# A change to a kernel

A Trainium2 kernel in raw Bass. Each change is traced through the code before it is run; then its result is given, and at the end why.

## The inputs

From the reference program:

~~~python
kernel_name = 'mk_xattn_seq_d2_seqx_r2_0ebb34'
~~~

The reference program's inputs, by name, type and shape:

~~~text
x: float32 [4, 2048, 512]
ctx_1024: float32 [4, 77, 512]
L0_xattn_Wq: float32 [512, 512]
L0_xattn_Wk: float32 [512, 512]
L0_xattn_Wv: float32 [512, 512]
L0_xattn_gamma_x: float32 [512]
L0_xattn_beta_x: float32 [512]
L0_xattn_gamma_f: float32 [512]
L0_xattn_beta_f: float32 [512]
L1_xattn_W_qkv: float32 [1536, 512]
L1_xattn_b_qkv: float32 [1536]
L1_xattn_W_o: float32 [512, 512]
L1_xattn_b_o: float32 [512]
L1_xattn_ln_gamma: float32 [512]
L1_xattn_ln_beta: float32 [512]
~~~

## The kernel

This version passes the check below. Parts that the changes do not touch are left out, as marked.

~~~python
from contextlib import ExitStack
import numpy as np
import concourse.bass as bass
from concourse import mybir
F32 = mybir.dt.float32
F32R = mybir.dt.float32r
F16 = mybir.dt.float16
ALU = mybir.AluOpType
ACT = mybir.ActivationFunctionType
AX = mybir.AxisListType
P = 128
HI, LO = 0, 1
# ... lines 13 to 15 left out
        self.first, self.middle, self.last, self.blocks = first, middle, last, blocks
    def done(self, m, item):
        if isinstance(m, int) and m == 0:
            return self.first.index(item) + 1
        if isinstance(m, int) and m == self.blocks - 1:
            return len(self.first) + len(self.middle) * (m - 1) + self.last.index(item) + 1
        return m * len(self.middle) + (len(self.first) - len(self.middle) + self.middle.index(item) + 1)
    def before(self, m, item):
        n = self.done(m, item) - 1
        return None if isinstance(n, int) and n == 0 else n
def build(nc, x, ctx_in, ctxT_in, wq0, wk0, wv0, gx, bx, gf, bf, w1T, bq1, bk1, bv1, woT, bo, lng, lnb, out):
    B, T, D = x.shape
    C = ctx_in.shape[1]
    H = 16
    HD = D // H
    KC = D // P
    TILES = 4
    ROWS = TILES * P
    BLOCKS = B * T // ROWS
    PER_BATCH = T // ROWS
    UNITS = 2 * TILES
    GH = P // HD
    GK = GH * C
# ... lines 39 to 41 left out
    VW = HD + 1
    EPS = 1e-5
    SCALE = 1.0 / float(np.sqrt(np.float32(HD)))
    BC = B * C
    spans = []
    slot = 0
    for j in range(CH):
        a, b = P * j // C, min(-(-min(P * (j + 1), UK) // C), UK // C)
        spans.append((a, b, slot))
# ... lines 51 to 79 stand in the diff
            return ctx.enter_context(nc.sbuf_tensor(name, shape, dt))
        def sem(name):
            return ctx.enter_context(nc.semaphore(name))
        scores = ctx.enter_context(nc.psum_tensor("scores", [P, 2, 2, 512], F32))
        turned = ctx.enter_context(nc.psum_tensor("turned", [P, 2, 512], F32))
        heads_out = ctx.enter_context(nc.psum_tensor("heads_out", [P, 512], F32))
        misc = ctx.enter_context(nc.psum_tensor("misc", [P, 512], F32))
        ident = sb("ident", [P, P])
# ... lines 88 to 90 left out
        w_o = [sb(f"w_o_{i}", [P, KC, D], F32R) for i in range(2)]
        k_all = [sb(f"k_all{l}", [P, B, 2, H // GH, C], F16) for l in range(2)]
        v_all = [sb(f"v_all{l}", [P, B, 2, 2 * SLOTS, VW], F16) for l in range(2)]
        k_now = [sb(f"k_now{l}", [P, 2, H // GH, GK], F16) for l in range(2)]
        v_now = [sb(f"v_now{l}", [P, 2, 2 * SLOTS, VW], F16) for l in range(2)]
        cols = sb("cols", [P, 10, KC])
        GX, BX, GF, BF, BQ, BK, BQ0, BKS, ZERO = range(9)
        rows_bc = sb("rows_bc", [P, 3, D])
        xin = sb("xin", [P, TILES, D])
        zc = sb("zc", [P, TILES, D])
        x1 = sb("x1", [P, TILES, D])
        x1b = sb("x1b", [P, TILES, D])
        xT = [sb(f"xT{i}", [P, KC, ROWS], F32R) for i in range(2)]
        cT = [sb(f"cT{i}", [P, KC, ROWS], F32R) for i in range(2)]
        q_all = sb("q_all", [P, 4 * KC * ROWS], F16)
        qT = [[q_all[:, (2 * l + i) * KC * ROWS:(2 * l + i + 1) * KC * ROWS].rearrange("p (k r) -> p k r", k=KC)
               for i in range(2)] for l in range(2)]
        prob = [sb(f"prob{i}", [P, UP]) for i in range(2)]
        probT = [[sb(f"probT{i}{s}", [P, UP], F16) for s in range(2)] for i in range(2)]
        top = sb("top", [P, 2, 8])
        rden = sb("rden", [P, 2, 8])
        stat = sb("stat", [P, TILES, 6])
        mv = sb("mv", [P, TILES, 2])
        rstd = sb("rstd", [P, TILES])
# ... lines 115 to 124 stand in the diff
        s_misc = sem("misc_made")
        s_high = sem("high_taken")
        s_low = sem("low_taken")
        s_scores = sem("scores_made")
        s_top = sem("top_found")
# ... lines 130 to 132 left out
        s_phigh = sem("prob_high")
        s_plow = sem("prob_low")
        s_pv = sem("heads_made")
        s_rden = sem("denominator_inverted")
        s_norm = sem("heads_normed")
        s_x1 = sem("x1_made")
        s_x1b = sem("x1_biased")
        s_stat = sem("stats_made")
        s_z = sem("z_made")
# ... lines 142 to 147 stand in the diff
        s_ctxT = sem("turned_context_loaded")
        s_cols = sem("columns_loaded")
        s_rows = sem("broadcast_rows_loaded")
        s_wraw = [sem(f"raw_weights_loaded{i}") for i in range(2)]
        s_clear = sem("cleared")
# ... lines 153 to 155 left out
        s_cturn = sem("context_turned")
# ... lines 157 to 162 left out
        s_klow = sem("keys_low")
# ... lines 164 to 168 left out
        s_place = sem("values_placed")
        s_crs = sem("context_rstd_steps")
# ... lines 171 to 180 left out
        x_v = x.rearrange("b (n p) d -> (b n) p d", p=P)
# ... lines 182 to 185 left out
        jobs = [(wview(wk0), None, wkv), (wview(wv0), None, wkv), (w1v[1], None, wkv), (w1v[2], None, wkv),
                (wview(wq0), GX, w_q0), (w1v[0], None, w_q1), (wview(woT), None, w_o)]
        def vnow(l, i, half, s, n):
            return v_now[l][:, i, half * SLOTS + s:half * SLOTS + s + n, :]
        block = ctx.enter_context(nc.Block())
        places = []
        for half in range(2):
            for j, (a, b, s) in enumerate(spans):
# ... lines 194 to 199 stand in the diff
                sp.dma_start(craw[0:C, b, :], ctx_in[b]).then_inc(s_ctx, 16)
            for c, src in enumerate((gx, bx, gf, bf, bq1, bk1)):
                sp.dma_start(cols[:, c, :], src).then_inc(s_cols, 16)
            for n in range(2):
                sp.dma_start(w_raw[n][:], jobs[n][0]).then_inc(s_wraw[n], 16)
            sp.dma_start(bv_bc[:], bv1.partition_broadcast(P)).then_inc(s_rows, 16)
            for c, src in enumerate((bo, lng, lnb)):
                sp.dma_start(rows_bc[:, c, :], src.partition_broadcast(P)).then_inc(s_rows, 16)
# ... lines 208 to 213 left out
            sp.dma_start(fnT[:], ctxT_in.rearrange("(k p) n -> p k n", p=P)).then_inc(s_ctxT, 16)
            def place(l):
                sp.wait_ge(s_vhigh, B * (l + 1))
                sp.wait_ge(s_vlow, B * (l + 1))
                for half, h, s, a, b, p0 in places:
                    sp.dma_start(v_all[l][p0:p0 + b - a, :, :, half * SLOTS + s, :].rearrange("p b i v -> p (b i) v"),
                                 vst[a:b, :, half * (H // 2) + h, :]).then_inc(s_place, 16)
            def raw(n):
# ... lines 222 to 250 stand in the diff
                sp.wait_ge(s_stored[t], 16 * BLOCKS)
        @block.gpsimd
        def _(pool):
            pool.memset(ones[:], 1.0).then_inc(s_id, 1)
            pool.wait_ge(s_id, 1)
            pool.affine_select(out=ident[:], in_=ones[:], compare_op=ALU.is_equal, fill=0.0, base=0,
                               pattern=[[-1, P]], channel_multiplier=1).then_inc(s_id, 1)
            for l in range(2):
                pool.memset(v_all[l][:], 0.0).then_inc(s_clear, 1)
                pool.memset(k_now[l][:], 0.0).then_inc(s_clear, 1)
            ones_at = vst[0:C, :, :, HD].rearrange("p (b i) h -> p b i h", i=2)
            pool.memset(ones_at[:, :, HI, :], 1.0).then_inc(s_clear, 1)
            pool.memset(ones_at[:, :, LO, :], 0.0).then_inc(s_clear, 1)
            for i in range(2):
# ... lines 265 to 295 stand in the diff
            def bias_x1(m, t, earlier):
                pool.wait_ge(s_x1, m * TILES + (t + 1))
                if earlier:
# ... lines 299 to 331 stand in the diff
            n = 0
            for k in range(KC):
                for a, b in ((HI, HI), (HI, LO), (LO, HI)):
                    mm = pe.matmul(dst, w[a][:, k, g * P:(g + 1) * P], act[b][:, k, :],
                                   start=(n == 0), stop=(n == 3 * KC - 1))
                    n += 1
            return mm
        @block.tensor
        def _(pe):
# ... lines 341 to 375 left out
            for g in range(KC):
                for k in range(KC):
                    mm = pe.matmul(misc[:, g:g + 1], w_raw[0][:, k, g * P:(g + 1) * P], cols[:, BX, k:k + 1],
                                   start=(k == 0), stop=(k == KC - 1))
            mm.then_inc(s_bias0, 1)
            pe.wait_ge(s_bq0, 1)
# ... lines 382 to 412 stand in the diff
                    for r, (i, j) in enumerate(((HI, HI), (HI, LO), (LO, HI))):
                        mm = pe.matmul(scores[:, half, g, 0:GK], q[i][:, 2 * half + g, t * P:(t + 1) * P],
                                       k_now[layer][:, j, 2 * half + g, :], start=(r == 0), stop=(r == 2))
                mm.then_inc(s_scores, 1)
            def turn_prob(m, layer, u):
                n = unit(m, layer, u)
# ... lines 419 to 424 stand in the diff
                        mm.then_inc(s_turned, 1)
            def weigh_values(m, layer, u):
                n = unit(m, layer, u)
                if not (isinstance(m, int) and m == 0 and layer == 0 and u == 0):
                    pe.wait_ge(s_norm, n - 1)
                half, y = u % 2, heads_out
                pt = probT
                for c, (a, b, s) in enumerate(spans):
                    if c in (0, 3):
                        pe.wait_ge(s_plow, 2 * n - (1 if c == 0 else 0))
                    for i, j in ((HI, HI), (HI, LO), (LO, HI)):
                        mm = pe.matmul(y[:, a * VW:b * VW], pt[i][u % 2][:, c * P:(c + 1) * P],
                                       vnow(layer, j, half, s, b - a),
# ... lines 438 to 476 stand in the diff
            for l in range(2):
                for g in range(KC):
                    act.wait_ge(s_kfull, KC * l + g + 1)
                    act.activation(k_all[l][:, :, HI, g, :], kf[:].rearrange("p (b c) -> p b c", b=B),
                                   ACT.Copy).then_inc(s_khigh, 1)
                for b in range(B):
                    act.wait_ge(s_vfull, B * l + b + 1)
                    if l and not b:
                        act.wait_ge(s_place, 16 * len(places))
                    act.activation(vst[0:C, 2 * b + HI, :, 0:HD], vf[0:C, :].rearrange("p (h d) -> p h d", h=H),
# ... lines 487 to 499 stand in the diff
                act.activation(p, p, ACT.Exp).then_inc(s_exp, 1)
            def prob_high(m, layer, u):
# ... lines 502 to 531 stand in the diff
            for b in range(B):
                dve.bn_stats(stat[0:C, b, :], craw[0:C, b, :]).then_inc(s_cstat, 1)
                dve.wait_ge(s_cstat, 2 * b + 1)
                dve.bn_aggr(mv[0:C, b, :], stat[0:C, b, :]).then_inc(s_cstat, 1)
            dve.wait_ge(s_cols, 16 * 6)
            for k in range(KC):
                dve.wait_ge(s_cturn, k + 1)
                dve.tensor_scalar(fnT[:, k, :], misc[:, 0:BC], cols[:, GF, k:k + 1], cols[:, BF, k:k + 1],
# ... lines 540 to 600 left out
            dve.wait_ge(s_bias0, 1)
            dve.tensor_copy(cols[:, BQ0, :], misc[:, 0:KC]).then_inc(s_bq0, 1)
            split_weights(5)
# ... lines 604 to 624 stand in the diff
                else:
                    dve.tensor_tensor(dst, src, high.bitcast(F32), ALU.subtract).then_inc(s_low, 1)
            def x_stats(m, t):
                n = m * (2 * TILES) + 2 * t
                dve.wait_ge(s_x[t], 16 * m + 16)
                if not (isinstance(m, int) and m == 0):
                    dve.wait_ge(s_z, (m - 1) * TILES + (t + 1))
                dve.bn_stats(stat[:, t, :], xin[:, t, :]).then_inc(s_stat, 1)
# ... lines 633 to 644 stand in the diff
                dve.tensor_tensor(prob[u % 2][:, 0:UK].rearrange("p (g h c) -> p g h c", g=2, c=C), s,
                                  mx.unsqueeze(3).to_broadcast([P, 2, GH, C]),
                                  ALU.subtract).then_inc(s_sub, 1)
            def prob_low(m, layer, u):
                for part, (a, b) in enumerate(((0, 3 * P), (3 * P, UP))):
# ... lines 650 to 717 stand in the diff
           L1_xattn_ln_gamma, L1_xattn_ln_beta):
    import concourse.bacc as bacc
    from concourse.bass_utils import run_bass_kernel_spmd
# ... lines 721 to 742 left out
~~~

## The check

Each version is built for the chip and then run in the instruction-level simulator with its race detector on. The run must end, and the outputs must be finite and agree with the reference within bounds. A version can fail by a data race, a semaphore race, a deadlock, NaN or inf, wrong values, a read of memory that it has not written, or a refusal by the build. The simulator fills memory that was never written with NaN and refuses most reads of bytes that still belong to an earlier tile.

## Change 1, to the kernel above

~~~diff
--- before.py
+++ after.py
@@ -51,29 +51,35 @@
         slot += b - a
     SLOTS = slot
     RENEWALS = GH + 1
-    def items(*names):
-        return [(n[:-1], int(n[-1])) for n in names]
-    head = items("zT0", "zT1", "zT2", "zT3", "qa0", "qa1", "qa2", "qa3")
-    attn0_plain = {2: ["xT0"], 4: ["xT1"], 6: ["xT2"]}
-    attn0_full = {0: ["cT0", "cT1"], 1: ["cT2", "cT3"], 2: ["wo0"], 3: ["wo1", "xT0"], 4: ["wo2"],
-                  5: ["xT1"], 6: [], 7: ["xT2"]}
-    tail0_plain = items("xT3", "qb0", "qb1", "qb2", "qb3")
-    tail0_full = items("wo3", "xT3", "qb0", "qb1", "qb2", "qb3")
-    attn0_plain = {u: items(*attn0_plain.get(u, [])) for u in range(UNITS)}
-    attn0_full = {u: items(*attn0_full.get(u, [])) for u in range(UNITS)}
-    attn1_full = {u: [head[u]] for u in range(UNITS)}
-    attn1_last = {u: [] for u in range(UNITS)}
-    end = items("cT0", "cT1", "cT2", "cT3", "wo0", "wo1", "wo2", "wo3")
+    def items(names):
+        return [(n[:-1], int(n[-1])) for n in names.split()]
+    def plan(a, b):
+        return {u: (items(a.get(u, "")), items(b.get(u, ""))) for u in range(UNITS)}
+    head = items("zT0 zT1 zT2 zT3 qa0 qa1 qa2 qa3")
+    plan0_first = plan({}, {3: "xT0", 5: "xT1", 7: "xT2"})
+    plan0 = plan({0: "cT0", 1: "cT2"}, {0: "cT1", 1: "cT3", 2: "wo0", 3: "xT0", 4: "wo1", 5: "xT1", 7: "xT2"})
+    gap_first = items("xT3 qb0 qb1 qb2 qb3")
+    gap = items("wo2 xT3 wo3 qb0 qb1 qb2 qb3")
+    plan1 = plan({0: "zT0", 1: "zT2"}, {0: "zT1", 1: "zT3", 2: "qa0", 3: "qa1", 4: "qa2", 5: "qa3"})
+    plan1_last = plan({}, {})
+    end = items("cT0 cT1 cT2 cT3 wo0 wo1 wo2 wo3")
     def flat(d):
-        return [i for u in range(UNITS) for i in d[u]]
-    first = [("a" + n, t) for n, t in head] + flat(attn0_plain) + tail0_plain + flat(attn1_full)
-    middle = flat(attn0_full) + tail0_full + flat(attn1_full)
-    last = flat(attn0_full) + tail0_full + flat(attn1_last) + [("e" + n, t) for n, t in end]
+        return [i for u in range(UNITS) for part in d[u] for i in part]
+    first = [("a" + n, t) for n, t in head] + flat(plan0_first) + gap_first + flat(plan1)
+    middle = flat(plan0) + gap + flat(plan1)
+    last = flat(plan0) + gap + flat(plan1_last) + [("e" + n, t) for n, t in end]
     no_wo = lambda l: [i for i in l if not i[0].endswith("wo")]
     MISC = Order(first, middle, last, BLOCKS)
     SPLIT = Order(no_wo(first), no_wo(middle), no_wo(last), BLOCKS)
     def unit(m, layer, u):
         return m * (2 * UNITS) + (layer * UNITS + u + 1)
+    def is_first(m):
+        return isinstance(m, int) and m == 0
+    def is_last(m):
+        return isinstance(m, int) and m == BLOCKS - 1
+    def plans(m):
+        return (plan0_first if is_first(m) else plan0, gap_first if is_first(m) else gap,
+                plan1_last if is_last(m) else plan1)
     ctx = ExitStack()
     with ctx:
         def sb(name, shape, dt=F32):
@@ -115,10 +121,12 @@
         stat2 = sb("stat2", [P, TILES, 6])
         mv2 = sb("mv2", [P, TILES, 2])
         eps = sb("eps", [P, 1])
-        idle_pool = sb("idle_pool", [P, 1])
+        zero = sb("zero", [P, 1])
         idle_dve = sb("idle_dve", [P, 1])
         minus_half = sb("minus_half", [P, 1])
         rstd2 = sb("rstd2", [P, TILES])
+        shift = sb("shift", [P, TILES])
+        shift2 = sb("shift2", [P, TILES])
         s_w = sem("weights_loaded")
         s_x = [sem(f"x_loaded{t}") for t in range(TILES)]
         s_stored = [sem(f"stored{t}") for t in range(TILES)]
@@ -142,6 +150,7 @@
         s_stat2 = sem("last_stats_made")
         s_rs = sem("rstd_steps")
         s_rs2 = sem("last_rstd_steps")
+        s_applied = sem("last_norm_applied")
         s_fin = sem("result_steps")
         s_kv = [sem(f"kv_now_ready{l}") for l in range(2)]
         s_ctx = sem("context_loaded")
@@ -194,6 +203,9 @@
                 for h in range(a, b):
                     lo, hi = max(h * C, P * j), min((h + 1) * C, P * (j + 1))
                     places.append((half, h, s + h - a, lo - h * C, hi - h * C, lo - P * j))
+        def bank_of(item, prefix=""):
+            turned_bank = {} if prefix else {("wo", 2): 0, ("wo", 3): 1, ("qb", 0): 0, ("qb", 2): 1}
+            return turned[:, turned_bank[item], :] if item in turned_bank else misc[:]
         @block.sync
         def _(sp):
             for b in range(B):
@@ -222,29 +234,32 @@
                 sp.wait_ge(s_wsplit, 2 * (n - 1))
                 sp.dma_start(w_raw[n % 2][:], jobs[n][0]).then_inc(s_wraw[n % 2], 16)
             raw(3)
-            sp.wait_ge(s_clear, 10)
+            sp.wait_ge(s_clear, 11)
             place(0)
             raw(4)
             raw(5)
             sp.wait_ge(s_bias0, 1)
             raw(6)
             place(1)
-            def loads_and_stores(m, more, earlier):
-                for t in range(TILES):
-                    if more:
-                        sp.wait_ge(s_x1, m * TILES + (t + 1))
-                        sp.dma_start(xin[:, t, :], x_v[bass.ds(m * TILES + (TILES + t), 1)].squeeze(0)
-                                     if not isinstance(m, int) else x_v[m * TILES + TILES + t]).then_inc(s_x[t], 16)
-                    if earlier:
+            def load(m, t):
+                sp.wait_ge(s_x1, (m - 1) * TILES + (t + 1))
+                src = x_v[m * TILES + t] if isinstance(m, int) else x_v[bass.ds(m * TILES + t, 1)].squeeze(0)
+                sp.dma_start(xin[:, t, :], src).then_inc(s_x[t], 16)
+            def loads_and_stores(m):
+                for what, t in ((load, 0), (store, 0), (load, 1), (store, 1), (load, 2), (load, 3), (store, 2),
+                                (store, 3)):
+                    if what is load and not is_last(m):
+                        load(m + 1, t)
+                    if what is store and not is_first(m):
                         store(m - 1, t)
             def store(m, t):
-                sp.wait_ge(s_fin, m * (3 * TILES) + 3 * (t + 1))
+                sp.wait_ge(s_fin, m * (2 * TILES) + 2 * (t + 1))
                 dst = out_v[m * TILES + t] if isinstance(m, int) else out_v[bass.ds(m * TILES + t, 1)].squeeze(0)
                 sp.dma_start(dst, x1b[:, t, :]).then_inc(s_stored[t], 16)
-            loads_and_stores(0, True, False)
+            loads_and_stores(0)
             with sp.Fori(1, BLOCKS - 1) as m:
-                loads_and_stores(m, True, True)
-            loads_and_stores(BLOCKS - 1, False, True)
+                loads_and_stores(m)
+            loads_and_stores(BLOCKS - 1)
             for t in range(TILES):
                 store(BLOCKS - 1, t)
             for t in range(TILES):
@@ -265,31 +280,29 @@
                 pool.memset(prob[i][:, UK:UP], 0.0).then_inc(s_clear, 1)
             pool.memset(minus_half[:], -0.5).then_inc(s_clear, 1)
             pool.memset(eps[:], EPS).then_inc(s_clear, 1)
-            pool.wait_ge(s_clear, 10)
-            def carry_wait():
-                pool.tensor_tensor(idle_pool[:], minus_half[:], minus_half[:], ALU.add)
-            def inverse_deviation(dst, var, n, signal, before):
-                pool.tensor_tensor(dst, var, eps[0:n, :], ALU.add).then_inc(signal, 1)
+            pool.memset(zero[:], 0.0).then_inc(s_clear, 1)
+            pool.wait_ge(s_clear, 11)
+            def inverse_deviation(dst, stats, n, signal, before):
+                pool.tensor_tensor(dst, stats[:, 1:2], eps[0:n, :], ALU.add).then_inc(signal, 1)
                 pool.wait_ge(signal, before + 1)
                 pool.tensor_tensor(dst, dst, minus_half[0:n, :], ALU.pow).then_inc(signal, 1)
                 pool.wait_ge(signal, before + 2)
-                carry_wait()
             for b in range(B):
                 pool.wait_ge(s_cstat, 2 * (b + 1))
-                inverse_deviation(rstd[0:C, b:b + 1], mv[0:C, b, 1:2], C, s_crs, 2 * b)
+                inverse_deviation(rstd[0:C, b:b + 1], mv[0:C, b, :], C, s_crs, 2 * b)
                 pool.tensor_scalar(zc[0:C, b, :], craw[0:C, b, :], mv[0:C, b, 0:1], rstd[0:C, b:b + 1],
                                    ALU.subtract, ALU.mult).then_inc(s_cz, 1)
-            def normalise(m, t):
-                if isinstance(m, int) and m == 1:
-                    pool.wait_ge(s_misc, MISC.done(0, ("azT", t)))
-                elif not isinstance(m, int) or m:
-                    pool.wait_ge(s_misc, MISC.done(m - 1, ("cT", t)))
+            def norm_columns(stats, r, sh, t, signal, before):
+                inverse_deviation(r[:, t:t + 1], stats[:, t, :], P, signal, before)
+                pool.tensor_tensor(sh[:, t:t + 1], stats[:, t, 0:1], r[:, t:t + 1], ALU.mult).then_inc(signal, 1)
+                pool.wait_ge(signal, before + 3)
+                pool.tensor_tensor(sh[:, t:t + 1], zero[:], sh[:, t:t + 1], ALU.subtract).then_inc(signal, 1)
+            def x_columns(m, t):
                 pool.wait_ge(s_stat, m * (2 * TILES) + 2 * (t + 1))
-                inverse_deviation(rstd[:, t:t + 1], mv[:, t, 1:2], P, s_rs, m * (2 * TILES) + 2 * t)
-                if isinstance(m, int) and m == 0:
-                    pool.wait_ge(s_cturn, KC)
-                pool.tensor_scalar(zc[:, t, :], xin[:, t, :], mv[:, t, 0:1], rstd[:, t:t + 1],
-                                   ALU.subtract, ALU.mult).then_inc(s_z, 1)
+                norm_columns(mv, rstd, shift, t, s_rs, m * (4 * TILES) + 4 * t)
+            def last_columns(m, t):
+                pool.wait_ge(s_stat2, m * (2 * TILES) + 2 * (t + 1))
+                norm_columns(mv2, rstd2, shift2, t, s_rs2, m * (4 * TILES) + 4 * t)
             def add_x(m, t):
                 pool.wait_ge(s_norm, unit(m, 0, 2 * t + 1))
                 pool.tensor_tensor(x1[:, t, :], x1[:, t, :], xin[:, t, :], ALU.add).then_inc(s_x1, 1)
@@ -299,33 +312,38 @@
                     pool.wait_ge(s_stored[t], 16 * m)
                 pool.tensor_tensor(x1b[:, t, :], x1[:, t, :], rows_bc[:, 0, :], ALU.add).then_inc(s_x1b, 1)
             def finish(m, t):
-                pool.wait_ge(s_stat2, m * (2 * TILES) + 2 * (t + 1))
-                inverse_deviation(rstd2[:, t:t + 1], mv2[:, t, 1:2], P, s_rs2, m * (2 * TILES) + 2 * t)
-                n = m * (3 * TILES) + 3 * t
+                n = m * (2 * TILES) + 2 * t
                 r = x1b[:, t, :]
-                pool.tensor_scalar(r, r, mv2[:, t, 0:1], rstd2[:, t:t + 1], ALU.subtract, ALU.mult).then_inc(s_fin, 1)
+                pool.wait_ge(s_applied, m * TILES + (t + 1))
+                pool.tensor_tensor(r, r, rows_bc[:, 1, :], ALU.mult).then_inc(s_fin, 1)
                 pool.wait_ge(s_fin, n + 1)
-                pool.tensor_tensor(r, r, rows_bc[:, 1, :], ALU.mult).then_inc(s_fin, 1)
-                pool.wait_ge(s_fin, n + 2)
                 pool.tensor_tensor(r, r, rows_bc[:, 2, :], ALU.add).then_inc(s_fin, 1)
             for t in range(TILES):
-                normalise(0, t)
-            def one(m, more, earlier):
-                order = ([("x", 0), ("f", 0), ("f", 1), ("x", 1), ("f", 2), ("x", 2), ("x", 3), ("f", 3)]
-                         if earlier else [("x", t) for t in range(TILES)])
-                for what, t in order:
-                    if what == "x":
-                        add_x(m, t)
-                    else:
+                x_columns(0, t)
+            def one(m):
+                before = [] if is_first(m) else [(last_columns, 0), (finish, 0), (last_columns, 1), (finish, 1)]
+                add_x(m, 0)
+                for n in range(1, TILES - 1):
+                    for f, t in before[2 * n - 2:2 * n]:
+                        f(m - 1, t)
+                    add_x(m, n)
+                add_x(m, TILES - 1)
+                for t in range(TILES):
+                    if not is_first(m) and t in (0, 2):
+                        last_columns(m - 1, 2 + t // 2)
+                    if not is_last(m):
+                        x_columns(m + 1, t)
+                for t in (2, 3):
+                    if not is_first(m):
                         finish(m - 1, t)
                 for t in range(TILES):
-                    if more:
-                        normalise(m + 1, t)
-                    bias_x1(m, t, earlier)
-            one(0, True, False)
+                    bias_x1(m, t, not is_first(m))
+            one(0)
             with pool.Fori(1, BLOCKS - 1) as m:
-                one(m, True, True)
-            one(BLOCKS - 1, False, True)
+                one(m)
+            one(BLOCKS - 1)
+            for t in range(TILES):
+                last_columns(BLOCKS - 1, t)
             for t in range(TILES):
                 finish(BLOCKS - 1, t)
         def project(pe, dst, w, act, g):
@@ -382,31 +400,57 @@
             pe.wait_ge(s_wsplit, 2 * len(jobs))
             turns = {"zT": (zc, s_z), "xT": (x1, s_x1), "cT": (zc, s_norm)}
             projections = {"qa": (w_q0, xT), "qb": (w_q1, xT)}
-            def do_misc(m, item, count_m, order_item):
+            def free_bank(m, item, prefix=""):
+                if item[0] == "qb" or item == ("wo", 3) and not prefix:
+                    last_of = {0: ("xT", 3), 1: ("xT", 3), 2: ("xT", 3) if is_first(m) else ("wo", 3),
+                               3: ("qb", 1)}
+                    return None if item[0] == "wo" else MISC.done(m, last_of[item[1]])
+                if item == ("xT", 3) and not is_first(m):
+                    return MISC.done(m, ("xT", 2))
+                if item == ("wo", 2) and not prefix:
+                    return None
+                return MISC.before(m, (prefix + item[0], item[1]))
+            def do_misc(m, item, prefix=""):
                 kind, t = item
-                free = MISC.before(count_m, order_item)
+                bank = bank_of(item, prefix)
+                free = free_bank(m, item, prefix)
                 if free is not None:
                     pe.wait_ge(s_low, free)
+                elif kind == "wo":
+                    pe.wait_ge(s_plow, 2 * unit(m, 0, UNITS - 1))
                 if kind in turns:
                     src, ready = turns[kind]
-                    pe.wait_ge(ready, unit(m, 1, 2 * t + 1) if kind == "cT" else m * TILES + (t + 1))
+                    if kind == "cT":
+                        pe.wait_ge(ready, unit(m if prefix else m - 1, 1, 2 * t + 1))
+                    elif kind == "zT" and not prefix:
+                        pe.wait_ge(ready, m * TILES + (TILES + t + 1))
+                    else:
+                        pe.wait_ge(ready, m * TILES + (t + 1))
                     for k in range(KC):
-                        mm = pe.transpose(misc[:, k * P:(k + 1) * P], src[:, t, k * P:(k + 1) * P], ident[:])
+                        mm = pe.transpose(bank[:, k * P:(k + 1) * P], src[:, t, k * P:(k + 1) * P], ident[:])
                 elif kind in projections:
                     w, act = projections[kind]
-                    mm = project(pe, misc[:], w, act, t)
+                    mm = project(pe, bank, w, act, t)
                 else:
                     n = 0
                     for k in range(KC):
                         for i, j in ((HI, HI), (HI, LO), (LO, HI)):
-                            mm = pe.matmul(misc[:], cT[i][:, k, t * P:(t + 1) * P], w_o[j][:, k, :],
+                            mm = pe.matmul(bank, cT[i][:, k, t * P:(t + 1) * P], w_o[j][:, k, :],
                                            start=(n == 0), stop=(n == 3 * KC - 1))
                             n += 1
                 mm.then_inc(s_misc, 1)
             def make_scores(m, layer, u):
                 t, half = u // 2, u % 2
                 n = unit(m, layer, u)
-                if not (isinstance(m, int) and m == 0 and layer == 0 and u < 2):
+                if u < 2:
+                    if layer:
+                        pe.wait_ge(s_low, MISC.done(m, ("qb", 2 * u + 1)))
+                    else:
+                        pe.wait_ge(s_low, MISC.done(0, ("aqa", 2 * u + 1)) if is_first(m) else
+                                   MISC.done(m - 1, ("qa", 2 * u + 1)))
+                    if u == 0:
+                        pe.wait_ge(s_kv[layer], m * RENEWALS + RENEWALS)
+                if not (is_first(m) and layer == 0 and u < 2):
                     pe.wait_ge(s_sub, n - 2)
                 q = qT[layer]
                 for g in range(2):
@@ -419,6 +463,8 @@
                 pe.wait_ge(s_exp, n)
                 if not (isinstance(m, int) and m == 0 and layer == 0 and u == 0):
                     pe.wait_ge(s_plow, 2 * n - 2)
+                if layer == 1 and u == 0:
+                    pe.wait_ge(s_low, MISC.done(m, ("qb", 2)))
                 for c in range(CH):
                     mm = pe.transpose(turned[:, c // 3, c % 3 * P:(c % 3 + 1) * P], prob[u % 2][:, c * P:(c + 1) * P], ident[:])
                     if c in (2, CH - 1):
@@ -438,39 +484,51 @@
                                        start=(c == 0 and i == HI and j == HI),
                                        stop=(c == CH - 1 and i == LO), skip_group_check=True)
                 mm.then_inc(s_pv, 1)
-            def attend(m, layer, plan, count_m):
-                pe.wait_ge(s_kv[layer], m * RENEWALS + RENEWALS)
-                make_scores(m, layer, 0)
-                make_scores(m, layer, 1)
+            for item in head:
+                do_misc(0, item, "a")
+            make_scores(0, 0, 0)
+            make_scores(0, 0, 1)
+            def attend(m, layer, steps, earlier):
                 for u in range(UNITS):
+                    at_a, at_b = steps[u]
                     turn_prob(m, layer, u)
+                    for item in at_a:
+                        do_misc(m, item)
+                    if u:
+                        weigh_values(m, layer, u - 1)
+                    elif earlier:
+                        weigh_values(m - 1, 1, UNITS - 1)
+                    if layer == 1 and u == 0:
+                        make_scores(m, 1, 1)
                     if u + 2 < UNITS:
                         make_scores(m, layer, u + 2)
-                    for item in plan[u]:
-                        src_m = m - 1 if item[0] in ("cT", "wo") else m + 1 if item[0] in ("zT", "qa") else m
-                        do_misc(src_m, item, m, item)
-                    weigh_values(m, layer, u)
-            for item in head:
-                do_misc(0, item, 0, ("a" + item[0], item[1]))
-            def one(m, plan0, tail, plan1):
-                pe.wait_ge(s_low, MISC.done(0, ("aqa", KC - 1)) if isinstance(m, int) and m == 0
-                           else MISC.done(m - 1, ("qa", KC - 1)))
-                attend(m, 0, plan0, m)
-                for item in tail:
-                    do_misc(m - 1 if item[0] == "wo" else m, item, m, item)
-                pe.wait_ge(s_low, MISC.done(m, ("qb", KC - 1)))
-                attend(m, 1, plan1, m)
-            one(0, attn0_plain, tail0_plain, attn1_full)
+                    elif layer == 1 and not is_last(m):
+                        make_scores(m + 1, 0, u + 2 - UNITS)
+                    for item in at_b:
+                        do_misc(m, item)
+            def one(m):
+                steps0, between, steps1 = plans(m)
+                attend(m, 0, steps0, not is_first(m))
+                weigh_values(m, 0, UNITS - 1)
+                for item in between:
+                    if item == ("qb", 3):
+                        make_scores(m, 1, 0)
+                    do_misc(m, item)
+                attend(m, 1, steps1, False)
+            one(0)
             with pe.Fori(1, BLOCKS - 1) as m:
-                one(m, attn0_full, tail0_full, attn1_full)
-            one(BLOCKS - 1, attn0_full, tail0_full, attn1_last)
+                one(m)
+            one(BLOCKS - 1)
+            weigh_values(BLOCKS - 1, 1, UNITS - 1)
             for item in end:
-                do_misc(BLOCKS - 1, item, BLOCKS - 1, ("e" + item[0], item[1]))
+                do_misc(BLOCKS - 1, item, "e")
         targets = {"zT": xT, "xT": xT, "cT": cT}
-        def high_low(kind, t, i):
+        def high_low(item, i, prefix=""):
+            kind, t = item
+            bank = bank_of(item, prefix)
             if kind in targets:
-                return targets[kind][i][:, :, t * P:(t + 1) * P], misc[:].rearrange("p (k r) -> p k r", k=KC)
-            return qT[0 if kind == "qa" else 1][i][:, t, :], misc[:]
+                return targets[kind][i][:, :, t * P:(t + 1) * P], bank.rearrange("p (k r) -> p k r", k=KC)
+            return qT[0 if kind == "qa" else 1][i][:, t, :], bank
         bias_col = {"qa": BQ0, "qb": BQ}
         @block.scalar
         def _(act):
@@ -487,13 +545,45 @@
                                    ACT.Copy).then_inc(s_vhigh, 1)
             act.wait_ge(s_bq0, 1)
             act.wait_ge(s_place, 2 * 16 * len(places))
-            def take_high(count_m, kind, t, order_item):
-                act.wait_ge(s_misc, MISC.done(count_m, order_item))
-                dst, src = high_low(kind, t, HI)
+            def take_high(m, item, prefix=""):
+                kind, t = item
+                if kind == "wo":
+                    return
+                act.wait_ge(s_misc, MISC.done(m, (prefix + kind, t)))
+                dst, src = high_low(item, HI, prefix)
                 if kind in bias_col:
                     act.activation(dst, src, ACT.Identity, bias=cols[:, bias_col[kind], t:t + 1]).then_inc(s_high, 1)
                 else:
                     act.activation(dst, src, ACT.Copy).then_inc(s_high, 1)
+            def normalise(m, t):
+                if isinstance(m, int) and m == 0:
+                    act.wait_ge(s_cturn, KC)
+                elif isinstance(m, int) and m == 1:
+                    act.wait_ge(s_misc, MISC.done(0, ("azT", t)))
+                else:
+                    act.wait_ge(s_misc, MISC.done(m - 1, ("cT", t)))
+                act.wait_ge(s_rs, m * (4 * TILES) + 4 * (t + 1))
+                act.activation(zc[:, t, :], xin[:, t, :], ACT.Identity, bias=shift[:, t:t + 1],
+                               scale=rstd[:, t:t + 1]).then_inc(s_z, 1)
+            def apply_last(m, t):
+                act.wait_ge(s_rs2, m * (4 * TILES) + 4 * (t + 1))
+                act.activation(x1b[:, t, :], x1b[:, t, :], ACT.Identity, bias=shift2[:, t:t + 1],
+                               scale=rstd2[:, t:t + 1]).then_inc(s_applied, 1)
+            def renew_kv(m, layer, part):
+                n = m // PER_BATCH
+                if is_first(m):
+                    act.wait_ge(s_clear, 11)
+                    act.wait_ge(s_klow, 2 * KC)
+                elif part in (0, GH):
+                    act.wait_ge(s_pv, unit(m - 1, layer, UNITS - 1))
+                a = k_all[layer] if part < GH else v_all[layer]
+                src = a[:, n] if isinstance(n, int) else a[:, bass.ds(n, 1)].squeeze(1)
+                if part < GH:
+                    r = slice(part * HD, (part + 1) * HD)
+                    act.activation(k_now[layer][r, :, :, part * C:(part + 1) * C], src[r], ACT.Copy)\
+                       .then_inc(s_kv[layer], 1)
+                else:
+                    act.activation(v_now[layer][:], src, ACT.Copy).then_inc(s_kv[layer], 1)
             def exponent(m, layer, u):
                 act.wait_ge(s_sub, unit(m, layer, u))
                 p = prob[u % 2][:, 0:UK]
@@ -502,30 +592,53 @@
                 for part, (a, b) in enumerate(((0, 3 * P), (3 * P, UP))):
                     act.wait_ge(s_turned, 2 * unit(m, layer, u) - 1 + part)
                     act.activation(probT[HI][u % 2][:, a:b], turned[:, part, 0:b - a], ACT.Copy).then_inc(s_phigh, 1)
-            def attend(m, layer, plan):
-                exponent(m, layer, 0)
-                for u in range(UNITS):
-                    prob_high(m, layer, u)
-                    if u + 1 < UNITS:
-                        exponent(m, layer, u + 1)
-                    for item in plan[u]:
-                        if item[0] != "wo":
-                            take_high(m, *item, item)
-            for kind, t in head:
-                take_high(0, kind, t, ("a" + kind, t))
-            def one(m, plan0, tail, plan1):
-                attend(m, 0, plan0)
-                for item in tail:
-                    if item[0] != "wo":
-                        take_high(m, *item, item)
-                attend(m, 1, plan1)
-            one(0, attn0_plain, tail0_plain, attn1_full)
+            for part in range(RENEWALS):
+                renew_kv(0, 0, part)
+            for t in range(TILES):
+                normalise(0, t)
+            for item in head:
+                take_high(0, item, "a")
+            exponent(0, 0, 0)
+            def one(m):
+                steps0, between, steps1 = plans(m)
+                for layer, steps in ((0, steps0), (1, steps1)):
+                    for u in range(UNITS):
+                        if u:
+                            for item in steps[u - 1][1]:
+                                take_high(m, item)
+                        prob_high(m, layer, u)
+                        for item in steps[u][0]:
+                            take_high(m, item)
+                        if u + 1 < UNITS:
+                            exponent(m, layer, u + 1)
+                        elif layer == 1 and not is_last(m):
+                            exponent(m + 1, 0, 0)
+                        if 2 <= u < 2 + RENEWALS:
+                            if layer == 0:
+                                renew_kv(m, 1, u - 2)
+                            elif not is_last(m):
+                                renew_kv(m + 1, 0, u - 2)
+                        if layer == 0 and not is_first(m) and u in (4, 6):
+                            apply_last(m - 1, u // 2 - 2)
+                    for item in steps[UNITS - 1][1]:
+                        take_high(m, item)
+                    if layer == 0:
+                        for item in between:
+                            if item == ("qb", 3):
+                                exponent(m, 1, 0)
+                            take_high(m, item)
+                            if item[0] == "qb" and not is_last(m):
+                                normalise(m + 1, item[1])
+                            if item[0] == "qb" and item[1] in (1, 3) and not is_first(m):
+                                apply_last(m - 1, 2 + item[1] // 2)
+            one(0)
             with act.Fori(1, BLOCKS - 1) as m:
-                one(m, attn0_full, tail0_full, attn1_full)
-            one(BLOCKS - 1, attn0_full, tail0_full, attn1_last)
-            for kind, t in end:
-                if kind != "wo":
-                    take_high(BLOCKS - 1, kind, t, ("e" + kind, t))
+                one(m)
+            one(BLOCKS - 1)
+            for item in end:
+                take_high(BLOCKS - 1, item, "e")
+            for t in range(TILES):
+                apply_last(BLOCKS - 1, t)
         @block.vector
         def _(dve):
             dve.wait_ge(s_ctx, 16 * B)
@@ -604,21 +717,23 @@
             split_weights(6)
             dve.wait_ge(s_bq0, 1)
             dve.wait_ge(s_cz, B)
-            def take_low(count_m, kind, t, order_item, src_m):
+            dve.wait_ge(s_place, 2 * 16 * len(places))
+            def take_low(m, item, prefix=""):
+                kind, t = item
                 if kind == "wo":
-                    dve.wait_ge(s_misc, MISC.done(count_m, order_item))
-                    dve.wait_ge(s_x1b, src_m * TILES + (t + 1))
-                    dve.tensor_tensor(x1b[:, t, :], misc[:], x1b[:, t, :], ALU.add).then_inc(s_low, 1)
-                    dve.wait_ge(s_low, MISC.done(count_m, order_item))
-                    n = src_m * (2 * TILES) + 2 * t
+                    b = m if prefix else m - 1
+                    dve.wait_ge(s_misc, MISC.done(m, (prefix + kind, t)))
+                    dve.wait_ge(s_x1b, b * TILES + (t + 1))
+                    dve.tensor_tensor(x1b[:, t, :], bank_of(item, prefix), x1b[:, t, :], ALU.add).then_inc(s_low, 1)
+                    dve.wait_ge(s_low, MISC.done(m, (prefix + kind, t)))
                     dve.bn_stats(stat2[:, t, :], x1b[:, t, :]).then_inc(s_stat2, 1)
-                    dve.wait_ge(s_stat2, n + 1)
+                    dve.wait_ge(s_stat2, b * (2 * TILES) + (2 * t + 1))
                     dve.memset(idle_dve[:], 0.0)
                     dve.bn_aggr(mv2[:, t, :], stat2[:, t, :]).then_inc(s_stat2, 1)
                     return
-                dve.wait_ge(s_high, SPLIT.done(count_m, order_item))
-                dst, src = high_low(kind, t, LO)
-                high, _ = high_low(kind, t, HI)
+                dve.wait_ge(s_high, SPLIT.done(m, (prefix + kind, t)))
+                dst, src = high_low(item, LO, prefix)
+                high, _ = high_low(item, HI, prefix)
                 if kind in bias_col:
                     dve.scalar_tensor_tensor(dst, src, cols[:, bias_col[kind], t:t + 1], high, ALU.add,
                                              ALU.subtract).then_inc(s_low, 1)
@@ -633,12 +748,16 @@
                 dve.wait_ge(s_stat, n + 1)
                 dve.memset(idle_dve[:], 0.0)
                 dve.bn_aggr(mv[:, t, :], stat[:, t, :]).then_inc(s_stat, 1)
+            def seen_scores(u):
+                return scores[:, u % 2, :, 0:GK].rearrange("p g (h c) -> p g h c", c=C), \
+                    top[:, u % 2, :].rearrange("p (g h) -> p g h", g=2)
+            def find_top(m, layer, u):
+                s, mx = seen_scores(u)
+                dve.wait_ge(s_scores, unit(m, layer, u))
+                dve.tensor_reduce(mx, s, AX.X, ALU.max).then_inc(s_top, 1)
             def subtract_top(m, layer, u):
                 n = unit(m, layer, u)
-                s = scores[:, u % 2, :, 0:GK].rearrange("p g (h c) -> p g h c", c=C)
-                mx = top[:, u % 2, :].rearrange("p (g h) -> p g h", g=2)
-                dve.wait_ge(s_scores, n)
-                dve.tensor_reduce(mx, s, AX.X, ALU.max).then_inc(s_top, 1)
+                s, mx = seen_scores(u)
                 dve.wait_ge(s_top, n)
                 if not (isinstance(m, int) and m == 0 and layer == 0 and u < 2):
                     dve.wait_ge(s_turned, 2 * n - 4)
@@ -650,68 +769,73 @@
                     dve.wait_ge(s_phigh, 2 * unit(m, layer, u) - 1 + part)
                     dve.tensor_tensor(probT[LO][u % 2][:, a:b], turned[:, part, 0:b - a], probT[HI][u % 2][:, a:b],
                                       ALU.subtract).then_inc(s_plow, 1)
+            def invert(m, layer, u):
+                y = heads_out[:, 0:8 * VW].rearrange("p (h v) -> p h v", v=VW)
+                dve.wait_ge(s_pv, unit(m, layer, u))
+                dve.reciprocal(rden[:, u % 2, :], y[:, :, HD]).then_inc(s_rden, 1)
             def norm_heads(m, layer, u):
                 n = unit(m, layer, u)
                 t, half = u // 2, u % 2
                 y = heads_out[:, 0:8 * VW].rearrange("p (h v) -> p h v", v=VW)
-                dve.wait_ge(s_pv, n)
-                dve.reciprocal(rden[:, u % 2, :], y[:, :, HD]).then_inc(s_rden, 1)
                 dve.wait_ge(s_rden, n)
                 to = (x1, zc)[layer][:, t, half * (D // 2):(half + 1) * (D // 2)]
-                if layer == 0 and not (isinstance(m, int) and m == 0):
+                if layer == 0 and not is_first(m):
                     dve.wait_ge(s_x1b, (m - 1) * TILES + (t + 1))
                 if layer == 1:
-                    at_end = isinstance(m, int) and m == BLOCKS - 1
-                    dve.wait_ge(s_misc, MISC.done(m, ("cT" if at_end else "zT", t)))
+                    dve.wait_ge(s_misc, MISC.done(m, ("cT" if is_last(m) else "zT", t)))
                 dve.tensor_tensor(to.rearrange("p (h d) -> p h d", d=HD), y[:, :, 0:HD],
                                   rden[:, u % 2, :].unsqueeze(2).to_broadcast([P, 8, HD]),
                                   ALU.mult).then_inc(s_norm, 1)
-            def renew_kv(m, layer):
-                n = m // PER_BATCH
-                if not (isinstance(m, int) and m == 0):
-                    dve.wait_ge(s_pv, unit(m - 1, layer, UNITS - 1))
-                else:
-                    dve.wait_ge(s_clear, 10)
-                    dve.wait_ge(s_klow, 2 * KC)
-                    dve.wait_ge(s_place, 2 * 16 * len(places))
-                ks = k_all[layer][:, n] if isinstance(n, int) else k_all[layer][:, bass.ds(n, 1)].squeeze(1)
-                vs = v_all[layer][:, n] if isinstance(n, int) else v_all[layer][:, bass.ds(n, 1)].squeeze(1)
-                for h in range(GH):
-                    r = slice(h * HD, (h + 1) * HD)
-                    dve.tensor_copy(k_now[layer][r, :, :, h * C:(h + 1) * C], ks[r]).then_inc(s_kv[layer], 1)
-                dve.tensor_copy(v_now[layer][:], vs).then_inc(s_kv[layer], 1)
-            def attend(m, layer, plan):
-                subtract_top(m, layer, 0)
-                for u in range(UNITS):
-                    if u >= 1:
-                        norm_heads(m, layer, u - 1)
-                    prob_low(m, layer, u)
-                    if u + 1 < UNITS:
-                        subtract_top(m, layer, u + 1)
-                    for kind, t in plan[u]:
-                        take_low(m, kind, t, (kind, t), m - 1 if kind == "wo" else m)
-                norm_heads(m, layer, UNITS - 1)
-            renew_kv(0, 0)
             for t in range(TILES):
                 x_stats(0, t)
-            for kind, t in head:
-                take_low(0, kind, t, ("a" + kind, t), 0)
-            def one(m, plan0, tail, plan1, more):
-                renew_kv(m, 1)
-                attend(m, 0, plan0)
-                for kind, t in tail:
-                    take_low(m, kind, t, (kind, t), m - 1 if kind == "wo" else m)
-                if more:
-                    renew_kv(m + 1, 0)
-                    for t in range(TILES):
-                        x_stats(m + 1, t)
-                attend(m, 1, plan1)
-            one(0, attn0_plain, tail0_plain, attn1_full, True)
+            for item in head:
+                take_low(0, item, "a")
+            find_top(0, 0, 0)
+            subtract_top(0, 0, 0)
+            def attend(m, layer, steps, earlier):
+                for u in range(UNITS):
+                    ahead = (m, layer, u + 1) if u + 1 < UNITS else (m + 1, 0, 0)
+                    has_ahead = u + 1 < UNITS or layer == 1 and not is_last(m)
+                    behind = (m, layer, u - 1) if u else (m - 1, 1, UNITS - 1)
+                    if has_ahead:
+                        find_top(*ahead)
+                    if u:
+                        for item in steps[u - 1][1]:
+                            take_low(m, item)
+                    if has_ahead:
+                        subtract_top(*ahead)
+                    prob_low(m, layer, u)
+                    for item in steps[u][0]:
+                        take_low(m, item)
+                    if u or earlier:
+                        invert(*behind)
+                        norm_heads(*behind)
+                for item in steps[UNITS - 1][1]:
+                    take_low(m, item)
+            def one(m):
+                steps0, between, steps1 = plans(m)
+                attend(m, 0, steps0, not is_first(m))
+                invert(m, 0, UNITS - 1)
+                norm_heads(m, 0, UNITS - 1)
+                for item in between:
+                    if item == ("qb", 3):
+                        find_top(m, 1, 0)
+                        subtract_top(m, 1, 0)
+                    take_low(m, item)
+                    if not is_last(m):
+                        if item == ("xT", 3):
+                            x_stats(m + 1, 0)
+                        if item[0] == "qb" and item[1] < 3:
+                            x_stats(m + 1, item[1] + 1)
+                attend(m, 1, steps1, False)
+            one(0)
             with dve.Fori(1, BLOCKS - 1) as m:
-                one(m, attn0_full, tail0_full, attn1_full, True)
-            one(BLOCKS - 1, attn0_full, tail0_full, attn1_last, False)
-            for kind, t in end:
-                take_low(BLOCKS - 1, kind, t, ("e" + kind, t), BLOCKS - 1)
+                one(m)
+            one(BLOCKS - 1)
+            invert(BLOCKS - 1, 1, UNITS - 1)
+            norm_heads(BLOCKS - 1, 1, UNITS - 1)
+            for item in end:
+                take_low(BLOCKS - 1, item, "e")
 _OUT = ((4, 2048, 512), "float32")
 def kernel(x, ctx_1024, L0_xattn_Wq, L0_xattn_Wk, L0_xattn_Wv, L0_xattn_gamma_x, L0_xattn_beta_x,
            L0_xattn_gamma_f, L0_xattn_beta_f, L1_xattn_W_qkv, L1_xattn_b_qkv, L1_xattn_W_o, L1_xattn_b_o,
~~~

### Trace

1. Hunks in order.
 - Plans become (a, b) pairs per unit; `MISC`/`SPLIT` are rebuilt; `plans`, `is_first`, `is_last` are added.
 - `idle_pool` goes; `zero`, `shift`, `shift2`, `s_applied` come.
 - `bank_of` puts wo2 and qb0 in `turned` bank 0, wo3 and qb2 in bank 1.
 - SP: `s_clear` 11, load/store reordered, `s_fin` 2 per tile.
 - Pool: `carry_wait` goes; column helpers; `normalise` and the final scaling move to ACT.
 - PE: `free_bank`, scores issued ahead, `weigh_values` one unit late.
 - ACT: `normalise`, `apply_last`, `renew_kv`.
 - DVE: `find_top`, `invert`, late `norm_heads`, scattered `x_stats`.

2. Counts. D=512, KC=4, GH=4, BLOCKS=16. First: 8 + 3 + 5 + 8 = 24. Middle: plan0 is cT0 cT1 cT2 cT3 wo0 xT0 wo1 xT1 xT2 (9), gap 7, plan1 8, so 24. qa0 has middle index 20, and first index 8+3+5+4=20. zT3 is 19 in both. Block 15 starts at 24+24*14=360=15*24. The loop expressions agree with the integer branches. PE, ACT and DVE each take a(u), then b(u), then a(u+1), so `s_misc`, `s_high`, `s_low` count in plan order; wo is absent from `SPLIT` and `take_high` returns on it.

3. Does any item overwrite a bank still read? Middle gap: wo2(b0) xT3(misc) wo3(b1) qb0(b0) qb1(misc) qb2(b1) qb3(misc). wo2 and wo3 wait `s_plow, 2 * unit(m, 0, UNITS - 1)`, so both `turned` banks are drained. xT3 waits for xT2, the last misc user. qb0 and qb1 wait for xT3, whose count includes wo2; qb2 waits for wo3; qb3 for qb1. In block 0 qb0 and qb2 wait only for xT3, but PE's `weigh_values(0, 0, 7)` already waited `s_plow` 2n at c=3. The low read follows the high read, so ACT is covered too. `turn_prob(m,1,0)` waits for qb2. zT0 takes `before`, which is qb3. Closed.

4. Late `weigh_values`: may `prob_high(n)` overwrite `probT` while unit n-2 is read? PE order is turn(n), weigh(n-1), with weigh(n-2) earlier, and the Trainium skill says matmuls complete in program order, so `s_turned` of n covers weigh(n-2). At layer 1 u=0, weigh(m,0,7) precedes the gap; at block m u=0, weigh(m-1,1,6) precedes. `heads_out` is guarded by `s_norm, n - 1`, and `invert` waits `s_pv`.

5. Scores ahead. (m,1,0) reads q groups 0 and 1 and waits for qb1; (m,1,1) waits for qb3; both wait `s_sub, n - 2`. (m+1,0,0) comes at layer 1 u=6, with qa1 and `s_kv[0]` at (m+1)*5+5. ACT renews parts 0..4 at u=2..6. At u=6 ACT first needs exponent 7, whose scores PE issued at u=5 and whose subtraction needs turned unit 5. No cycle. Part 0 waits `s_pv` of the same layer's last unit one block earlier: for layer 1 that is weigh(m-1,1,7) at PE u=0, and renewal begins at u=2. `v_now` and `k_now` are therefore free.

6. DVE at layer 1 u=0: `find_top(m,1,1)` needs scores that PE issues after turn_prob(1,0) and zT0. zT0 needs `s_z` and qb3 low, both from the gap. Then `take_low` zT0 follows `prob_low`. PE's zT2 at u=1 needs zT1 low; DVE takes zT1 before subtracting unit 2, which needs only turned unit 0. At layer 0 u=1, cT3 needs `s_norm` of (m-1,1,7); DVE does that norm at u=0 after cT0, and PE weighs it after issuing cT0. Progress holds.

7. Gap with the statistics. DVE: wo2, xT3, x_stats(m+1,0), wo3, qb0, x_stats 1, qb1, x_stats 2, qb2, x_stats 3, top and subtract, qb3. Pool: add_x 3, last_columns 2, x_columns 0, 1, last_columns 3, x_columns 2, 3. ACT: xT3, qb0, norm0, qb1, norm1, apply2, qb2, norm2, exponent, qb3, norm3, apply3. norm2 needs x_stats 2 (after qb1) and wo3's statistics (before qb0); norm3 needs x_stats 3 (after qb2). SP loads 2 and 3 come before store 2, and stores 0 and 1 need finishes 0 and 1, which rest on ACT u=4 and u=6. apply 1 at u=6 needs wo1, taken by DVE at u=5. No cycle.

8. Pool counts: four increments per tile; waits are before+1, +2, +3, and ACT waits 4(t+1) on base 16m. Tiles run 0..3 in each of `s_rs` and `s_rs2`, with x_columns(0..3) first and last_columns(15, t) at the tail. The context path still adds 2 to `s_crs` per b. `s_fin` base is 8m+2t, and store waits 8m+2(t+1). `s_applied` goes 0,1,2,3 per block.

9. Was `carry_wait` needed? It wrote only `idle_pool`. Each dependent Pool instruction still follows a `wait_ge` on its producer's increment, which is the fence the skill requires. The final increment of each column is consumed through ACT's wait.

10. Reuse of small buffers. `rstd`/`shift` for m+1: x_stats(m+1,t) waits `s_z` of m, so ACT has read them. `rstd2`/`shift2`: finish(m-1,t) waited `s_applied` before last_columns(m,t). `mv2`: the wo take waits `s_x1b`, which lies after last_columns of the prior block on Pool, and Pool's own waits closed those reads. `x1b`: bias_x1 waits `s_stored` 16m, matching store(m-1).

11. `zc`: normalise(0) waits `s_cturn`, normalise(1) azT, later blocks cT of the block before. norm_heads layer 1 waits zT (cT in block 15). `xin`: load(m+1) waits add_x(m), which descends from normalise(m).

12. Legality. ACT takes [P,1] fp32 `scale` and `bias` from SBUF, which the activation allows. `renew_kv` copies the fp16 keys on 32-partition slices with three free dims. ACT has waited `s_place`, `s_clear` 11 and `s_klow`. `zero` is the eleventh clear. Pool touches no PSUM. x*r - mean*r is the same normalisation up to fp32 rounding.

13. End list: the prefix sends every item to misc and `free_bank` to `before`. ecT3 needs norm (15,1,7), made before the end items on DVE, and PE weighed it first. apply_last(15) follows the cT takes, and nothing in them depends on it.

14. Weighing. No fault was found. The riskiest new accesses are the gap's writes into `turned`, closed by `pe.wait_ge(s_plow, 2 * unit(m, 0, UNITS - 1))` and, on return, `MISC.done(m, ("qb", 2))`. The forecast is a pass; residual risk lies in left-out lines.

Verdict before the run: it passes the check (chance of passing: 84 in 100).

### Result

The version passed the check.

## Why change 1 passed

A near version deadlocked:

~~~text
DeadlockException: Deadlock detected!
simulate(): machine quiescent with 7 timeline(s) still parked — deadlock:
  Core 0: DVE waits for SP, SP waits for PL, PL waits for DVE.
  The program has branches, so an instruction said to be still to come may never run.
  Core 0: DVE is stuck at I-5059 (RegisterAlu, just before kernel.py:744): x_loaded3 (Sem104) is 32 and must be >= 48. SP I-228 (DMACopy, kernel.py:248) would add 16, but comes 3 instructions after I-5638, where SP is stuck.
[cut]
~~~

From that version to this one:

~~~diff
--- before.py
+++ after.py
@@ -242,11 +242,14 @@
             raw(6)
             place(1)
-            def loads_and_stores(m, more, earlier):
-                for t in range(TILES):
-                    if more:
-                        sp.wait_ge(s_x1, m * TILES + (t + 1))
-                        sp.dma_start(xin[:, t, :], x_v[bass.ds(m * TILES + (TILES + t), 1)].squeeze(0)
-                                     if not isinstance(m, int) else x_v[m * TILES + TILES + t]).then_inc(s_x[t], 16)
-                    if earlier:
+            def load(m, t):
+                sp.wait_ge(s_x1, (m - 1) * TILES + (t + 1))
+                src = x_v[m * TILES + t] if isinstance(m, int) else x_v[bass.ds(m * TILES + t, 1)].squeeze(0)
+                sp.dma_start(xin[:, t, :], src).then_inc(s_x[t], 16)
+            def loads_and_stores(m):
+                for what, t in ((load, 0), (store, 0), (load, 1), (store, 1), (load, 2), (load, 3), (store, 2),
+                                (store, 3)):
+                    if what is load and not is_last(m):
+                        load(m + 1, t)
+                    if what is store and not is_first(m):
                         store(m - 1, t)
             def store(m, t):
@@ -254,8 +257,8 @@
                 dst = out_v[m * TILES + t] if isinstance(m, int) else out_v[bass.ds(m * TILES + t, 1)].squeeze(0)
                 sp.dma_start(dst, x1b[:, t, :]).then_inc(s_stored[t], 16)
-            loads_and_stores(0, True, False)
+            loads_and_stores(0)
             with sp.Fori(1, BLOCKS - 1) as m:
-                loads_and_stores(m, True, True)
-            loads_and_stores(BLOCKS - 1, False, True)
+                loads_and_stores(m)
+            loads_and_stores(BLOCKS - 1)
             for t in range(TILES):
                 store(BLOCKS - 1, t)
~~~

The easiest place to break was the order on SP. In a block with `more` work and an earlier block, Pool runs `x_columns(m + 1, t)` for all four tiles, and only then `finish(m - 1, 2)` and `finish(m - 1, 3)`. `x_columns(m + 1, 3)` waits on `s_stat`. DVE raises that in `x_stats(m + 1, 3)`, after `dve.wait_ge(s_x[t], 16 * m + 16)`. So load 3 must be issued before SP waits for finish 2. The order `(load, 2), (load, 3), (store, 2)` keeps this.

The near version's loop alternated load and store per tile, putting `store(m - 1, 2)` before load 3. The store waited for `s_fin`, Pool waited for DVE, and DVE waited for the load. The message names that ring: "DVE waits for SP, SP waits for PL, PL waits for DVE", with `x_loaded3` at 32 and 48 needed. Since 16·2+16 = 48, this is tile 3 of block 2, requested in block 1, the first block with stores. The load is "3 instructions after" SP's stuck point, which is likely store 2's `s_fin` wait. Stores 0 and 1 may stay early: Pool runs their finishes before any `x_columns`. The rule comes from the code: a queue stuck at a wait issues nothing behind it. The message confirms it.

On a chip. No chip run of this version is shown, and a pass in the simulator leaves that open.

The trace in hindsight. Step 7 decided it: "SP loads 2 and 3 come before store 2, and stores 0 and 1 need finishes 0 and 1". It quotes the right order and Pool's list, but does not spell out that finishes 2 and 3 stand behind `x_columns` 3; step 14 ranks the `turned` banks as riskier. Recounted: 24 items per block, start 360 for block 15, eleven clears, four column increments per tile, and `s_fin` 8m + 2(t+1) all hold. The pass settles, for the simulator, the doubts about progress, bank reuse and late weighing. Step 3's use of the c = 3 wait leans on `CH`, whose line is left out.

To carry over. When loads and stores share one in-order queue and the consumer engine's order changes, check for each store that its producer does not stand behind work that needs a load queued after that store. Try it in the first block that has both.
